# A change to a kernel

A Trainium2 kernel in Tile for eight cores. Each change is traced through the code before it is run; then its result is given, and at the end why.

## The inputs

From the reference program:

~~~python
kernel_name = 'mk_sandwich_d1_jaxref_r8_fd0450'
~~~

The reference program's inputs, by name, type and shape, before any split over the cores:

~~~text
L0_attn_hidden_states: bfloat16 [2, 512, 512]
L0_attn_in_proj_w: bfloat16 [18560, 512]
L0_attn_conv_w: bfloat16 [10240, 1, 4]
L0_attn_conv_b: bfloat16 [10240]
L0_attn_dt_bias: bfloat16 [128]
L0_attn_D: bfloat16 [128]
L0_attn_norm_w: bfloat16 [8192]
L0_attn_out_proj_w: bfloat16 [512, 8192]
L0_ffn_w1: bfloat16 [1376, 512]
L0_ffn_w3: bfloat16 [1376, 512]
L0_ffn_w2: bfloat16 [512, 1376]
L0_ffn_lora_A1: bfloat16 [16, 512]
L0_ffn_lora_B1: bfloat16 [1376, 16]
L0_ffn_lora_A3: bfloat16 [16, 512]
L0_ffn_lora_B3: bfloat16 [1376, 16]
L0_ffn_lora_A2: bfloat16 [16, 1376]
L0_ffn_lora_B2: bfloat16 [512, 16]
~~~

## The kernel

This version passes the check below.

~~~python
import concourse.bass as bass
from concourse import mybir
from concourse.kernels.custom_comms.mesh import tile_mesh_allgather_device, tile_mesh_alltoall_device
BF = mybir.dt.bfloat16
F32 = mybir.dt.float32
I32 = mybir.dt.int32
ALU = mybir.AluOpType
ACT = mybir.ActivationFunctionType
ALL8 = ("core_a", "core_b", "hbm")
GROUPS = [list(range(8))]
EPS = 1e-5
def input_shard_spec():
    return {
        "L0_attn_dt_bias": (ALL8,),
        "L0_attn_D": (ALL8,),
        "L0_attn_norm_w": (ALL8,),
        "L0_attn_out_proj_w": (None, ALL8),
    }
def kernel(tc, ins, outs):
    with tc.manual_schedule():
        body(tc, ins, outs)
def body(tc, ins, outs):
    nc = tc.nc
    V, S, G, PE, SP = nc.vector, nc.scalar, nc.gpsimd, nc.tensor, nc.sync
    hs = ins["L0_attn_hidden_states"].rearrange("b s d -> (b s) d")
    win = ins["L0_attn_in_proj_w"]
    convw = ins["L0_attn_conv_w"].rearrange("c o k -> c (o k)")
    convb = ins["L0_attn_conv_b"]
    wo = ins["L0_attn_out_proj_w"]
    w1, w3, w2 = ins["L0_ffn_w1"], ins["L0_ffn_w3"], ins["L0_ffn_w2"]
    out = outs[0].rearrange("b s d -> (b s) d")
    pid_sp = SP.partition_id()
    pid_g = G.partition_id()
    pid_v = V.partition_id()
    with tc.sbuf_pool(name="con", bufs=1) as con, tc.sbuf_pool(name="wk", bufs=2) as wk, \
            tc.psum_pool(name="ps", bufs=1) as ps:
        def bank(shape, dt=F32):
            return ps.tile(shape, dt, name="bk", tag="bk", bufs=8)
        def h2k(shape, dt=BF, name="h2"):
            return wk.tile(shape, dt, name=name, tag="h2", bufs=8)
        S.preload_act_table_set("natural_log_exp_and_others")
        xr = con.tile([128, 8, 512], BF, name="xr", tag="xr")
        hs_t = hs.rearrange("(t p) d -> p t d", p=128)
        for i in range(4):
            (SP if i < 2 else S).dma_start(out=xr[:, 2 * i:2 * i + 2, :], in_=hs_t[:, 2 * i:2 * i + 2, :])
        ident = con.tile([128, 128], BF, name="ident")
        tri = con.tile([128, 128], BF, name="tri")
        tri32 = con.tile([128, 128], F32, name="tri32")
        trigt = con.tile([128, 128], BF, name="trigt")
        ones32 = con.tile([128, 128], F32, name="ones32")
        iot = con.tile([128, 128], I32, name="iot")
        V.memset(ident[:], 1.0)
        V.memset(tri[:], 1.0)
        V.memset(trigt[:], 1.0)
        V.memset(ones32[:], 1.0)
        eps_t = con.tile([128, 1], F32, name="eps_t")
        V.memset(eps_t[:], EPS)
        nh = con.tile([128, 1], F32, name="nh")
        V.memset(nh[:], -0.5)
        G.affine_select(out=ident[:], in_=ident[:], pattern=[[-1, 128]], compare_op=ALU.is_equal, fill=0.0, base=0, channel_multiplier=1)
        G.affine_select(out=tri[:], in_=tri[:], pattern=[[1, 128]], compare_op=ALU.is_ge, fill=0.0, base=0, channel_multiplier=-1)
        G.affine_select(out=trigt[:], in_=trigt[:], pattern=[[-1, 128]], compare_op=ALU.is_ge, fill=0.0, base=-1, channel_multiplier=1)
        G.iota(iot[:], pattern=[[1, 128]], base=1, channel_multiplier=0)
        V.tensor_copy(tri32[:], tri[:])
        aneg = con.tile([128, 16], F32, name="aneg")
        V.tensor_scalar(aneg[:], iot[:, bass.ds(pid_v * 16, 16)], -1.0, None, op0=ALU.mult)
        wdt = con.tile([128, 4, 16], BF, name="wdt")
        wbc = con.tile([128, 2, 4, 128], BF, name="wbc")
        wx = con.tile([128, 2, 4, 512], BF, name="wx", tag="wx")
        wg = con.tile([128, 2, 4, 512], BF, name="wg", tag="wg")
        woT = con.tile([128, 8, 512], BF, name="woT")
        w1T = con.tile([128, 4, 1376], BF, name="w1T")
        w3T = con.tile([128, 4, 1376], BF, name="w3T")
        w2T = con.tile([128, 11, 512], BF, name="w2T")
        a1s = con.tile([128, 4, 16], BF, name="a1s")
        a3s = con.tile([128, 4, 16], BF, name="a3s")
        a2s = con.tile([128, 11, 16], BF, name="a2s")
        cw = con.tile([128, 10, 4], BF, name="cw")
        cb = con.tile([128, 10], BF, name="cb")
        dtb = con.tile([128, 16], BF, name="dtb")
        dd = con.tile([128, 16], BF, name="dd")
        nw = con.tile([128, 8], BF, name="nw")
        bcat = con.tile([128, 11, 32], BF, name="bcat")
        b2s = con.tile([128, 4, 16], BF, name="b2s")
        x_own = [con.tile([64, 512], BF, name="x_own%d" % b) for b in range(2)]
        TR = SP.dma_start_transpose
        with nc.allow_non_contiguous_dma(reason="small params"):
            G.dma_start(out=cw[:, 0:8, :], in_=convw[bass.ds(pid_g * 1024, 1024), :].rearrange("(c p) k -> p c k", p=128))
            G.dma_start(out=cw[:, 8, :], in_=convw[bass.ds(pid_g * 128 + 8192, 128), :])
            G.dma_start(out=cw[:, 9, :], in_=convw[bass.ds(pid_g * 128 + 9216, 128), :])
            G.dma_start(out=cb[:, 0:8], in_=convb[bass.ds(pid_g * 1024, 1024)].rearrange("(c p) -> p c", p=128))
            G.dma_start(out=cb[:, 8:9], in_=convb[bass.ds(pid_g * 128 + 8192, 128)].unsqueeze(1))
            G.dma_start(out=cb[:, 9:10], in_=convb[bass.ds(pid_g * 128 + 9216, 128)].unsqueeze(1))
            TR(out=wdt[:], in_=win[bass.ds(pid_sp * 16 + 18432, 16), :])
            SP.dma_start(out=dtb[:], in_=ins["L0_attn_dt_bias"][:].unsqueeze(0).to_broadcast([128, 16]))
            TR(out=wbc[:, 0], in_=win[bass.ds(pid_sp * 128 + 16384, 128), :])
            TR(out=wbc[:, 1], in_=win[bass.ds(pid_sp * 128 + 17408, 128), :])
            for i in range(2):
                TR(out=wx[:, i], in_=win[bass.ds(pid_sp * 1024 + 8192 + 512 * i, 512), :])
            for i in range(2):
                TR(out=wg[:, i], in_=win[bass.ds(pid_sp * 1024 + 512 * i, 512), :])
            SP.dma_start(out=dd[:], in_=ins["L0_attn_D"][:].unsqueeze(0).to_broadcast([128, 16]))
            SP.dma_start(out=nw[:], in_=ins["L0_attn_norm_w"].rearrange("(k p) -> p k", p=128))
            TR(out=woT[:], in_=wo[:])
            TR(out=w1T[:], in_=w1[:])
            TR(out=w3T[:], in_=w3[:])
            TR(out=w2T[:, 0:10, :], in_=w2[:, 0:1280])
            TR(out=w2T[:, 10:11, :], in_=w2[:, 1248:1376])
            TR(out=a1s[:], in_=ins["L0_ffn_lora_A1"][:])
            TR(out=a3s[:], in_=ins["L0_ffn_lora_A3"][:])
            TR(out=a2s[:, 0:10, :], in_=ins["L0_ffn_lora_A2"][:, 0:1280])
            TR(out=a2s[:, 10:11, :], in_=ins["L0_ffn_lora_A2"][:, 1248:1376])
            for o, nm in ((0, "L0_ffn_lora_B1"), (16, "L0_ffn_lora_B3")):
                SP.dma_start(out=bcat[:, 0:10, o:o + 16], in_=ins[nm][0:1280, :].rearrange("(j p) r -> p j r", p=128))
                SP.dma_start(out=bcat[:, 10, o:o + 16], in_=ins[nm][1248:1376, :])
            SP.dma_start(out=b2s[:], in_=ins["L0_ffn_lora_B2"].rearrange("(j p) r -> p j r", p=128))
            for b in range(2):
                for c in range(4):
                    SP.dma_start(out=x_own[b][16 * c:16 * c + 16, :], in_=hs[bass.ds(pid_sp * 16 + (b * 512 + c * 128), 16), :])
        hT = con.tile([128, 4, 1024], BF, name="hT")
        def ln_pair(i):
            mv = wk.tile([128, 2, 2], F32, name="mvp")
            for j in range(2):
                st = wk.tile([128, 6], F32, name="st")
                V.bn_stats(st[:], xr[:, 2 * i + j, :])
                V.bn_aggr(mv[:, j, :], st[:])
            rs = wk.tile([128, 2], F32, name="rsp")
            S.activation(rs[:], mv[:, :, 1], ACT.Ln, bias=eps_t[:])
            S.activation(rs[:], rs[:], ACT.Exp, scale=-0.5)
            for j in range(2):
                t = 2 * i + j
                xn = h2k([128, 512], name="xn")
                V.tensor_scalar(xn[:], xr[:, t, :], mv[:, j, 0:1], rs[:, j:j + 1], op0=ALU.subtract, op1=ALU.mult)
                pt = bank([128, 4, 128], BF)
                for k in range(4):
                    PE.transpose(pt[:, k, :], xn[:, k * 128:(k + 1) * 128], ident[:])
                S.copy(hT[:, :, t * 128:(t + 1) * 128], pt[:])
        dt = con.tile([128, 8, 16], F32, name="dt")
        dA = con.tile([128, 8, 16], F32, name="dA")
        ee = con.tile([128, 3, 8, 16], F32, name="ee")
        def dt_a(b):
            bs = slice(b * 4, b * 4 + 4)
            pdt = bank([128, 4, 16])
            for t in range(4):
                for k in range(4):
                    PE.matmul(pdt[:, t, :], lhsT=hT[:, k, (b * 4 + t) * 128:(b * 4 + t + 1) * 128], rhs=wdt[:, k, :], start=(k == 0), stop=(k == 3))
            z = wk.tile([128, 4, 16], F32, name="z")
            V.tensor_tensor(z[:], pdt[:], dtb[:].unsqueeze(1).to_broadcast([128, 4, 16]), op=ALU.add)
            az = wk.tile([128, 4, 16], F32, name="az")
            V.scalar_tensor_tensor(az[:], z[:], -1.0, z[:], op0=ALU.mult, op1=ALU.max)
            S.activation(az[:], az[:], ACT.Exp, scale=-1.0)
            S.activation(az[:], az[:], ACT.Ln, bias=1.0)
            V.scalar_tensor_tensor(dt[:, bs], z[:], 0.0, az[:], op0=ALU.max, op1=ALU.add)
            V.tensor_scalar(dt[:, bs], dt[:, bs], 0.001, 100.0, op0=ALU.max, op1=ALU.min)
            V.tensor_tensor(dA[:, bs], dt[:, bs], aneg[:].unsqueeze(1).to_broadcast([128, 4, 16]), op=ALU.mult)
        def dt_b(b):
            bs = slice(b * 4, b * 4 + 4)
            pcs = bank([128, 2, 64])
            dAf = dA[:, bs].rearrange("p t h -> p (t h)")
            PE.matmul(pcs[:, 0, :], lhsT=tri32[:], rhs=dAf, start=True, stop=True)
            PE.matmul(pcs[:, 1, :], lhsT=ones32[:], rhs=dAf, start=True, stop=True)
            cs = wk.tile([128, 2, 64], F32, name="cs")
            V.tensor_copy(cs[:], pcs[:])
            S.activation(ee[:, 0:2, bs], cs[:].rearrange("p a (t h) -> p a t h", h=16), ACT.Exp)
            dif = wk.tile([128, 4, 16], F32, name="dif")
            V.tensor_tensor(dif[:].rearrange("p t h -> p (t h)"), cs[:, 1, :], cs[:, 0, :], op=ALU.subtract)
            S.activation(ee[:, 2, bs], dif[:], ACT.Exp)
            V.tensor_tensor(ee[:, 2, bs], ee[:, 2, bs], dt[:, bs], op=ALU.mult)
        Rt, Lt = {}, {}
        def rmat(t, eng):
            for q in range(2):
                R = wk.tile([128, 8, 128], BF, name="R", bufs=3)
                Rt[t, q] = R
                if eng is V:
                    for h in range(8):
                        V.tensor_scalar(R[:, h, :], tri[:], dA[:, t, q * 8 + h:q * 8 + h + 1], None, op0=ALU.mult)
                else:
                    G.tensor_tensor(R[:], tri[:].unsqueeze(1).to_broadcast([128, 8, 128]),
                                    dA[:, t, q * 8:q * 8 + 8].unsqueeze(2).to_broadcast([128, 8, 128]), op=ALU.mult)
        def seg(t, q):
            if q == 0:
                Lt[t] = wk.tile([128, 16, 128], BF, name="L", bufs=5)
            pg = bank([128, 4, 128])
            PE.matmul(pg[:].rearrange("p h l -> p (h l)"), lhsT=trigt[:], rhs=Rt[t, q // 2][:, (q % 2) * 4:(q % 2) * 4 + 4, :], start=True, stop=True)
            S.activation(Lt[t][:, q * 4:q * 4 + 4, :], pg[:], ACT.Exp)
        acc = {}
        P4 = [con.tile([128, 516], BF, name="P%d" % i) for i in range(4)]
        pctr = [0]
        Pof = {}
        def proj(b, ct):
            pp = bank([128, 512])
            for k in range(4):
                w = wbc[:, ct - 8, k, :] if ct >= 8 else wx[:, ct // 4, k, (ct % 4) * 128:(ct % 4 + 1) * 128]
                PE.matmul(pp[:], lhsT=w, rhs=hT[:, k, b * 512:(b + 1) * 512], start=(k == 0), stop=(k == 3))
            P = P4[pctr[0] % 4]
            pctr[0] += 1
            S.copy(P[:, 4:516], pp[:])
            Pof[b, ct] = P
        def conv(b, ct):
            P = Pof[b, ct]
            if ct >= 8:
                if ct == 8:
                    acc[b, 'bc'] = wk.tile([128, 2, 512], BF, name="accbc", bufs=1)
                a = acc[b, 'bc'][:, ct - 8, :]
            else:
                acc[b, ct] = wk.tile([128, 512], BF, name="acc", bufs=9)
                a = acc[b, ct][:]
            V.tensor_scalar(a, P[:, 4:516], cwf[:, ct, 3:4], cbf[:, ct:ct + 1], op0=ALU.mult, op1=ALU.add)
            for k in range(3):
                tm = wk.tile([128, 512], BF, name="tm", bufs=2)
                V.tensor_scalar(tm[:], P[:, 1 + k:513 + k], cwf[:, ct, k:k + 1], None, op0=ALU.mult)
                V.tensor_tensor(a, a, tm[:], op=ALU.add)
        bcT, btok, xtok, sg = {}, {}, {}, {}
        def bc_silu(b):
            bcT[b] = wk.tile([128, 2, 512], BF, name="bcT")
            btok[b] = wk.tile([128, 4, 128], BF, name="btok")
            S.activation(bcT[b][:], acc[b, 'bc'][:], ACT.Silu)
            pt = bank([128, 4, 128], BF)
            for t in range(4):
                PE.transpose(pt[:, t, :], bcT[b][:, 0, t * 128:(t + 1) * 128], ident[:])
            V.tensor_copy(btok[b][:], pt[:])
        def xT(b, i):
            if i == 0:
                xtok[b] = con.tile([128, 4, 1024], BF, name="xtok%d" % b, tag=("xtok", "wx")[b])
            pt = bank([128, 4, 2, 128], BF)
            for j in range(2):
                for t in range(4):
                    PE.transpose(pt[:, t, j, :], acc[b, 2 * i + j][:, t * 128:(t + 1) * 128], ident[:])
            S.activation(xtok[b][:, :, i * 256:(i + 1) * 256], pt[:].rearrange("p t j c -> p t (j c)"), ACT.Silu)
        def gate(t, j):
            if j == 0:
                sg[t] = wk.tile([128, 1024], BF, name="sg", bufs=5)
            pp = bank([128, 512])
            for k in range(4):
                PE.matmul(pp[:], lhsT=hT[:, k, t * 128:(t + 1) * 128], rhs=wg[:, j, k, :], start=(k == 0), stop=(k == 3))
            S.activation(sg[t][:, j * 512:(j + 1) * 512], pp[:], ACT.Silu)
        DI = con.tile([128, 16, 128], BF, name="DI")
        def make_di():
            G.tensor_tensor(DI[:], ident[:].unsqueeze(1).to_broadcast([128, 16, 128]),
                            dd[:].unsqueeze(2).to_broadcast([128, 16, 128]), op=ALU.mult)
        xd, xw, tm2, prev, ygs, ygTs, sss = {}, {}, {}, {}, {}, {}, {}
        def s1(b, c):
            t = b * 4 + c
            tk = slice(c * 128, (c + 1) * 128)
            pcb = bank([128, 128])
            PE.matmul(pcb[:], lhsT=bcT[b][:, 0, tk], rhs=bcT[b][:, 1, tk], start=True, stop=True)
            cbm = wk.tile([128, 128], BF, name="cbm")
            V.tensor_tensor(cbm[:], pcb[:], tri[:], op=ALU.mult)
            V.tensor_tensor(Lt[t][:], Lt[t][:], cbm[:].unsqueeze(1).to_broadcast([128, 16, 128]), op=ALU.mult)
            xt = xtok[b][:, c, :].rearrange("p (h d) -> p h d", d=64)
            if c < 3:
                xw[t] = h2k([128, 16, 64], name="xw")
                G.tensor_tensor(xw[t][:], xt, ee[:, 2, t, :].unsqueeze(2).to_broadcast([128, 16, 64]), op=ALU.mult)
            xd[t] = h2k([128, 16, 64], name="xd")
            G.tensor_tensor(xd[t][:], xt, dt[:, t, :].unsqueeze(2).to_broadcast([128, 16, 64]), op=ALU.mult)
        def stt(b, c):
            t = b * 4 + c
            np_ = wk.tile([128, 1024], BF, name="prev", bufs=3)
            if c > 0:
                tm2 = h2k([128, 16, 64], name="tm2")
                G.tensor_tensor(tm2[:], prev[t - 1][:].rearrange("p (h d) -> p h d", d=64),
                                ee[:, 1, t, :].unsqueeze(2).to_broadcast([128, 16, 64]), op=ALU.mult)
                tm2f = tm2[:].rearrange("p h d -> p (h d)")
            xwf = xw[t][:].rearrange("p h d -> p (h d)")
            for j in range(2):
                sl = slice(j * 512, (j + 1) * 512)
                pst = bank([128, 512])
                PE.matmul(pst[:], lhsT=btok[b][:, c, :], rhs=xwf[:, sl], start=True, stop=True)
                if c == 0:
                    S.copy(np_[:, sl], pst[:])
                else:
                    V.tensor_tensor(np_[:, sl], pst[:], tm2f[:, sl], op=ALU.add)
            prev[t] = np_
        pys, pos = {}, {}
        def s2(b, c):
            t = b * 4 + c
            tk = slice(c * 128, (c + 1) * 128)
            for j in range(2):
                if c > 0:
                    po = bank([128, 512])
                    PE.matmul(po[:], lhsT=bcT[b][:, 1, tk], rhs=prev[t - 1][:, j * 512:(j + 1) * 512], start=True, stop=True)
                    pos[t, j] = po
            for j in range(2):
                py = bank([128, 512])
                for i in range(8):
                    h = j * 8 + i
                    o = py[:, i * 64:(i + 1) * 64]
                    PE.matmul(o, lhsT=DI[:, h, :], rhs=xtok[b][:, c, h * 64:(h + 1) * 64], start=True, stop=False)
                    PE.matmul(o, lhsT=Lt[t][:, h, :], rhs=xd[t][:, h, :], start=False, stop=True)
                pys[t, j] = py
        def s3(b, c):
            t = b * 4 + c
            yg = h2k([128, 1024], name="yg")
            ygs[t] = yg
            t1 = h2k([128, 16, 64], name="t1") if c > 0 else None
            for j in range(2):
                if c > 0:
                    V.tensor_tensor(t1[:, j * 8:j * 8 + 8, :], pos[t, j][:].rearrange("p (h d) -> p h d", d=64),
                                    ee[:, 0, t, j * 8:j * 8 + 8].unsqueeze(2).to_broadcast([128, 8, 64]), op=ALU.mult)
            for j in range(2):
                sl = slice(j * 512, (j + 1) * 512)
                if c > 0:
                    V.tensor_tensor(yg[:, sl], pys[t, j][:], t1[:, j * 8:j * 8 + 8, :].rearrange("p h d -> p (h d)"), op=ALU.add)
                else:
                    V.tensor_tensor(yg[:, sl], pys[t, j][:], sg[t][:, sl], op=ALU.mult)
            if c > 0:
                V.tensor_tensor(yg[:], yg[:], sg[t][:], op=ALU.mult)
        def s4(b, c):
            t = b * 4 + c
            yg = ygs[t]
            pt = bank([128, 8, 128], BF)
            for k in range(8):
                PE.transpose(pt[:, k, :], yg[:, k * 128:(k + 1) * 128], ident[:])
            sq = h2k([128, 1024], name="sq")
            ss = wk.tile([128, 1], F32, name="ss")
            S.activation(sq[:], yg[:], ACT.Square, accum_out=ss[:])
            ygT = h2k([128, 8, 128], name="ygT")
            ygTs[t] = ygT
            S.copy(ygT[:], pt[:])
            r1 = wk.tile([128, 1], F32, name="r1", bufs=3)
            sss[t] = r1
            V.tensor_scalar(r1[:], ss[:], 1.0 / 1024.0, EPS, op0=ALU.mult, op1=ALU.add)
            G.tensor_tensor(r1[:], r1[:], nh[:], op=ALU.pow)
        def s5(b, c):
            t = b * 4 + c
            pout = bank([128, 512])
            for k in range(8):
                PE.matmul(pout[:], lhsT=ygTs[t][:, k, :], rhs=woT[:, k, :], start=(k == 0), stop=(k == 7))
            part = wk.tile([128, 512], BF, name="part", bufs=2)
            S.activation(part[:], pout[:], ACT.Copy, scale=sss[t][:, 0:1])
            o = recv[64 * b + 16 * c:64 * b + 16 * c + 16]
            cc.remote_dma_broadcast_einops(o, part[:], remote_sem=cc.sems[b], rearrange="R (S p) f -> S p R f")
        aT = con.tile([128, 2, 4, 128], BF, name="aT")
        a2T = con.tile([128, 11, 128], BF, name="a2T")
        bT = con.tile([128, 1408], BF, name="bT")
        b2T = con.tile([128, 512], BF, name="b2T")
        def prep0():
            G.memset(aT[:], 0.0)
            G.memset(a2T[:], 0.0)
            G.memset(bT[:], 0.0)
            G.memset(b2T[:], 0.0)
        def prep1():
            for k in range(8):
                V.tensor_scalar(woT[:, k, :], woT[:, k, :], nwf[:, k:k + 1], None, op0=ALU.mult)
        def prep2():
            V.tensor_copy(aT[:, 0, :, 0:16], a1s[:])
            V.tensor_copy(aT[:, 1, :, 16:32], a3s[:])
            V.tensor_copy(a2T[:, :, 0:16], a2s[:])
            for j0 in range(0, 11, 6):
                n = min(6, 11 - j0)
                pt = bank([32, 6, 128], BF)
                for j in range(n):
                    PE.transpose(pt[:, j, :], bcat[:, j0 + j, :], ident[:])
                V.tensor_scalar(bT[0:32, j0 * 128:(j0 + n) * 128], pt[:, 0:n, :].rearrange("p j c -> p (j c)"), 2.0, None, op0=ALU.mult)
            pt = bank([16, 4, 128], BF)
            for j in range(4):
                PE.transpose(pt[:, j, :], b2s[:, j, :], ident[:])
            V.tensor_scalar(b2T[0:16, :], pt[:].rearrange("p j c -> p (j c)"), 2.0, None, op0=ALU.mult)
        F = {}
        def rstd_small(src):
            st = wk.tile([64, 6], F32, name="st6")
            V.bn_stats(st[:], src)
            mv = wk.tile([64, 2], F32, name="mv6")
            V.bn_aggr(mv[:], st[:])
            rs = wk.tile([64, 1], F32, name="rs6")
            V.tensor_scalar(rs[:], mv[:, 1:2], EPS, None, op0=ALU.add)
            G.tensor_tensor(rs[:], rs[:], nh[0:64], op=ALU.pow)
            return mv, rs
        def f0(b):
            cc.wait_inc(cc.sems[b], 64, acquire=[recv[64 * b:64 * b + 64]])
            po = bank([64, 512])
            for r in range(8):
                PE.matmul(po[:], lhsT=ident[64 * b:64 * b + 64, 64 * b:64 * b + 64], rhs=recv[64 * b:64 * b + 64, r, :], start=(r == 0), stop=(r == 7))
            mv, rs = rstd_small(po[:])
            x1 = wk.tile([64, 512], F32, name="x1")
            V.tensor_scalar(x1[:], po[:], mv[:, 0:1], rs[:, 0:1], op0=ALU.subtract, op1=ALU.mult)
            V.tensor_tensor(x1[:], x1[:], x_own[b][:], op=ALU.add)
            mv, rs = rstd_small(x1[:])
            hn = h2k([64, 512], name="hn")
            V.tensor_scalar(hn[:], x1[:], mv[:, 0:1], rs[:, 0:1], op0=ALU.subtract, op1=ALU.mult)
            F[b, 'x1'], F[b, 'hn'] = x1, hn
        def f1(b):
            pt = bank([128, 4, 64], BF)
            for k in range(4):
                PE.transpose(pt[:, k, :], F[b, 'hn'][:, k * 128:(k + 1) * 128], ident[0:64, 0:64])
            h2T = wk.tile([128, 4, 64], BF, name="h2T")
            V.tensor_copy(h2T[:], pt[:])
            pu = bank([128, 2, 64])
            for m in range(2):
                for k in range(4):
                    PE.matmul(pu[:, m, :], lhsT=aT[:, m, k, :], rhs=h2T[:, k, :], start=(k == 0), stop=(k == 3))
            u = wk.tile([128, 2, 64], BF, name="u")
            V.tensor_copy(u[:], pu[:])
            F[b, 'h2T'], F[b, 'u'] = h2T, u
        def f2(b, i):
            j0 = i * 4
            n = min(4, 11 - j0)
            h2T, u = F[b, 'h2T'], F[b, 'u']
            if i == 0:
                F[b, 'g'] = h2k([128, 11, 64], name="g")
            g = F[b, 'g']
            pf = bank([128, 2, 4, 64])
            for m, wT in ((0, w1T), (1, w3T)):
                for j in range(j0, j0 + n):
                    c0 = min(j * 128, 1248)
                    o = pf[:, m, j - j0, :]
                    for k in range(4):
                        PE.matmul(o, lhsT=wT[:, k, c0:c0 + 128], rhs=h2T[:, k, :], start=(k == 0), stop=False)
                    PE.matmul(o, lhsT=bT[:, j * 128:(j + 1) * 128], rhs=u[:, m, :], start=False, stop=True)
            sl = wk.tile([128, 4, 64], BF, name="sl")
            S.activation(sl[:, 0:n, :], pf[:, 0, 0:n, :], ACT.Silu)
            V.tensor_tensor(g[:, j0:j0 + n, :], pf[:, 1, 0:n, :], sl[:, 0:n, :], op=ALU.mult)
            if i == 2:
                V.memset(g[0:32, 10, :], 0.0)
        def f3(b):
            g = F[b, 'g']
            pf2 = bank([64, 512])
            for j in range(11):
                PE.matmul(pf2[:], lhsT=g[:, j, :], rhs=w2T[:, j, :], start=(j == 0), stop=False)
            pv = bank([128, 64])
            for j in range(11):
                PE.matmul(pv[:], lhsT=a2T[:, j, :], rhs=g[:, j, :], start=(j == 0), stop=(j == 10))
            vv = wk.tile([128, 64], BF, name="vv")
            V.tensor_copy(vv[:], pv[:])
            PE.matmul(pf2[:], lhsT=vv[:], rhs=b2T[:], start=False, stop=True)
            F[b, 'pf2'] = pf2
        def f4(b):
            pf2 = F[b, 'pf2']
            mv, rs = rstd_small(pf2[:])
            ln2 = h2k([64, 512], F32, name="ln2")
            V.tensor_scalar(ln2[:], pf2[:], mv[:, 0:1], rs[:, 0:1], op0=ALU.subtract, op1=ALU.mult)
            fin = h2k([64, 512], name="fin")
            V.tensor_tensor(fin[:], ln2[:], F[b, 'x1'][:], op=ALU.add)
            cc.remote_dma_broadcast_einops(every[64 * b:64 * b + 64], fin[:], remote_sem=cc.sems[2 + b], repeat="R p f -> S p R f")
        def f5(b):
            cc.wait_inc(cc.sems[2 + b], 16, acquire=[every[64 * b:64 * b + 64]])
            ov = out.rearrange("(b c r p) d -> b c p r d", b=2, c=4, r=8)
            for c in range(4):
                SP.dma_start(out=ov[b, c], in_=every[64 * b + 16 * c:64 * b + 16 * c + 16])
        cwf = con.tile([128, 10, 4], F32, name="cwf")
        cbf = con.tile([128, 10], F32, name="cbf")
        nwf = con.tile([128, 8], F32, name="nwf")
        for p_ in P4:
            V.memset(p_[:, 0:4], 0.0)
        ln_pair(0)
        ln_pair(1)
        V.tensor_copy(cwf[:], cw[:])
        V.tensor_copy(cbf[:], cb[:])
        dt_a(0)
        proj(0, 8)
        proj(0, 9)
        rmat(0, V)
        rmat(1, G)
        conv(0, 8)
        dt_b(0)
        proj(0, 0)
        conv(0, 9)
        seg(0, 0)
        seg(0, 1)
        ln_pair(2)
        seg(0, 2)
        seg(0, 3)
        proj(0, 1)
        rmat(2, G)
        conv(0, 0)
        ln_pair(3)
        proj(0, 2)
        conv(0, 1)
        for q in range(4):
            seg(1, q)
        dt_a(1)
        proj(0, 3)
        conv(0, 2)
        rmat(3, G)
        dt_b(1)
        proj(0, 4)
        conv(0, 3)
        for q in range(4):
            seg(2, q)
        proj(0, 5)
        conv(0, 4)
        proj(0, 6)
        conv(0, 5)
        for q in range(4):
            seg(3, q)
        proj(0, 7)
        prep0()
        make_di()
        bc_silu(0)
        gate(0, 0)
        xT(0, 0)
        gate(0, 1)
        conv(0, 6)
        xT(0, 1)
        gate(1, 0)
        conv(0, 7)
        xT(0, 2)
        gate(1, 1)
        gate(2, 0)
        xT(0, 3)
        gate(2, 1)
        gate(3, 0)
        gate(3, 1)
        recv = con.tile([128, 8, 512], BF, name="recv", tag="xr")
        every = con.tile([128, 8, 512], BF, name="every")
        with tc.collective(replica_groups=GROUPS, shared_outs=[recv[:], every[:]], sems=4) as cc:
            V.tensor_copy(nwf[:], nw[:])
            def A1(i):
                todo = [lambda: (rmat(4, G), proj(1, 8)), lambda: (conv(1, 8), proj(1, 9)), lambda: (conv(1, 9), [seg(4, q) for q in range(4)]),
                        lambda: (proj(1, 0), rmat(5, G)), lambda: (conv(1, 0), proj(1, 1)), lambda: (conv(1, 1), [seg(5, q) for q in range(4)]),
                        lambda: (proj(1, 2), rmat(6, G)), lambda: (conv(1, 2), proj(1, 3)), lambda: (conv(1, 3), [seg(6, q) for q in range(4)]),
                        lambda: (proj(1, 4), rmat(7, G)), lambda: (conv(1, 4), proj(1, 5)), lambda: (conv(1, 5), proj(1, 6)),
                        lambda: conv(1, 6), lambda: (proj(1, 7), conv(1, 7)), lambda: [seg(7, q) for q in range(4)],
                        lambda: (bc_silu(1), xT(1, 0)), lambda: gate(4, 0),
                        lambda: (xT(1, 1), gate(4, 1)), lambda: gate(5, 0), lambda: (xT(1, 2), gate(5, 1)),
                        lambda: gate(6, 0), lambda: (gate(6, 1), xT(1, 3)), lambda: (gate(7, 0), gate(7, 1))]
                if i < len(todo):
                    todo[i]()
            def B(b):
                yield s1(b, 0)
                yield s1(b, 1)
                yield stt(b, 0)
                yield s2(b, 0)
                yield s3(b, 0)
                yield s1(b, 2)
                yield stt(b, 1)
                yield s2(b, 1)
                yield s4(b, 0)
                yield s3(b, 1)
                yield s5(b, 0)
                yield s1(b, 3)
                yield stt(b, 2)
                yield s2(b, 2)
                yield s4(b, 1)
                yield s3(b, 2)
                yield s5(b, 1)
                yield s2(b, 3)
                yield s4(b, 2)
                yield s3(b, 3)
                yield s5(b, 2)
                yield s4(b, 3)
                yield s5(b, 3)
            for i, _ in enumerate(B(0)):
                A1(i)
                if i == 7:
                    prep1()
                if i == 12:
                    prep2()
            for i, _ in enumerate(B(1)):
                if i == 3:
                    f0(0)
                if i == 6:
                    f1(0)
                if i in (8, 10, 12):
                    f2(0, (i - 8) // 2)
                if i == 15:
                    f3(0)
                if i == 17:
                    f4(0)
                if i == 22:
                    f5(0)
            f0(1)
            f1(1)
            for i in range(3):
                f2(1, i)
            f3(1)
            f4(1)
            f5(1)
~~~

## The check

Each version is built for the chip and then run in the instruction-level simulator with its race detector on. The run must end, and the outputs must be finite and agree with the reference within bounds. A version can fail by a data race, a semaphore race, a deadlock, NaN or inf, wrong values, a read of memory that it has not written, or a refusal by the build. The simulator fills memory that was never written with NaN and refuses most reads of bytes that still belong to an earlier tile. Tile gives a tile its slot at its first write; tiles of one tag take their slots in the order in which the code first writes them, while other ready work may be reordered; a deadlock over slots is found when the kernel is built.

## Change 1, to the kernel above

~~~diff
--- before.py
+++ after.py
@@ -29,20 +29,19 @@
     wo = ins["L0_attn_out_proj_w"]
     w1, w3, w2 = ins["L0_ffn_w1"], ins["L0_ffn_w3"], ins["L0_ffn_w2"]
     out = outs[0].rearrange("b s d -> (b s) d")
-    pid_sp = SP.partition_id()
-    pid_g = G.partition_id()
-    pid_v = V.partition_id()
     with tc.sbuf_pool(name="con", bufs=1) as con, tc.sbuf_pool(name="wk", bufs=2) as wk, \
             tc.psum_pool(name="ps", bufs=1) as ps:
         def bank(shape, dt=F32):
             return ps.tile(shape, dt, name="bk", tag="bk", bufs=8)
         def h2k(shape, dt=BF, name="h2"):
             return wk.tile(shape, dt, name=name, tag="h2", bufs=8)
-        S.preload_act_table_set("natural_log_exp_and_others")
         xr = con.tile([128, 8, 512], BF, name="xr", tag="xr")
         hs_t = hs.rearrange("(t p) d -> p t d", p=128)
         for i in range(4):
-            (SP if i < 2 else S).dma_start(out=xr[:, 2 * i:2 * i + 2, :], in_=hs_t[:, 2 * i:2 * i + 2, :])
+            (SP if i % 2 == 0 else S).dma_start(out=xr[:, i, :], in_=hs_t[:, i, :])
+        pid_sp = SP.partition_id()
+        S.preload_act_table_set("natural_log_exp_and_others")
+        S.dma_start(out=xr[:, 4:8, :], in_=hs_t[:, 4:8, :])
         ident = con.tile([128, 128], BF, name="ident")
         tri = con.tile([128, 128], BF, name="tri")
         tri32 = con.tile([128, 128], F32, name="tri32")
@@ -62,6 +61,8 @@
         G.affine_select(out=trigt[:], in_=trigt[:], pattern=[[-1, 128]], compare_op=ALU.is_ge, fill=0.0, base=-1, channel_multiplier=1)
         G.iota(iot[:], pattern=[[1, 128]], base=1, channel_multiplier=0)
         V.tensor_copy(tri32[:], tri[:])
+        pid_g = G.partition_id()
+        pid_v = V.partition_id()
         aneg = con.tile([128, 16], F32, name="aneg")
         V.tensor_scalar(aneg[:], iot[:, bass.ds(pid_v * 16, 16)], -1.0, None, op0=ALU.mult)
         wdt = con.tile([128, 4, 16], BF, name="wdt")
@@ -183,53 +184,60 @@
             pg = bank([128, 4, 128])
             PE.matmul(pg[:].rearrange("p h l -> p (h l)"), lhsT=trigt[:], rhs=Rt[t, q // 2][:, (q % 2) * 4:(q % 2) * 4 + 4, :], start=True, stop=True)
             S.activation(Lt[t][:, q * 4:q * 4 + 4, :], pg[:], ACT.Exp)
-        acc = {}
-        P4 = [con.tile([128, 516], BF, name="P%d" % i) for i in range(4)]
+        NP = 6
+        Pb = [con.tile([128, 516], BF, name="P%d" % i) for i in range(NP)]
         pctr = [0]
-        Pof = {}
+        Pof, accbc, axs = {}, {}, {}
+        dg = con.tile([128, 8, 3, 128], BF, name="dg")
+        def make_dg():
+            for ct in range(8):
+                G.tensor_tensor(dg[:, ct], ident[:].unsqueeze(1).to_broadcast([128, 3, 128]),
+                                cw[:, ct, 0:3].unsqueeze(2).to_broadcast([128, 3, 128]), op=ALU.mult)
         def proj(b, ct):
             pp = bank([128, 512])
             for k in range(4):
                 w = wbc[:, ct - 8, k, :] if ct >= 8 else wx[:, ct // 4, k, (ct % 4) * 128:(ct % 4 + 1) * 128]
                 PE.matmul(pp[:], lhsT=w, rhs=hT[:, k, b * 512:(b + 1) * 512], start=(k == 0), stop=(k == 3))
-            P = P4[pctr[0] % 4]
+            P = Pb[pctr[0] % NP]
             pctr[0] += 1
             S.copy(P[:, 4:516], pp[:])
             Pof[b, ct] = P
-        def conv(b, ct):
+            if ct < 8:
+                a = wk.tile([128, 512], BF, name="ax", bufs=NP)
+                V.tensor_scalar(a[:], P[:, 4:516], cwf[:, ct, 3:4], cbf[:, ct:ct + 1], op0=ALU.mult, op1=ALU.add)
+                axs[b, ct] = a
+        def convbc(b, ct):
             P = Pof[b, ct]
-            if ct >= 8:
-                if ct == 8:
-                    acc[b, 'bc'] = wk.tile([128, 2, 512], BF, name="accbc", bufs=1)
-                a = acc[b, 'bc'][:, ct - 8, :]
-            else:
-                acc[b, ct] = wk.tile([128, 512], BF, name="acc", bufs=9)
-                a = acc[b, ct][:]
+            if ct == 8:
+                accbc[b] = wk.tile([128, 2, 512], BF, name="accbc", bufs=1)
+            a = accbc[b][:, ct - 8, :]
             V.tensor_scalar(a, P[:, 4:516], cwf[:, ct, 3:4], cbf[:, ct:ct + 1], op0=ALU.mult, op1=ALU.add)
             for k in range(3):
-                tm = wk.tile([128, 512], BF, name="tm", bufs=2)
+                tm = wk.tile([128, 512], BF, name="tm", bufs=1)
                 V.tensor_scalar(tm[:], P[:, 1 + k:513 + k], cwf[:, ct, k:k + 1], None, op0=ALU.mult)
                 V.tensor_tensor(a, a, tm[:], op=ALU.add)
         bcT, btok, xtok, sg = {}, {}, {}, {}
         def bc_silu(b):
             bcT[b] = wk.tile([128, 2, 512], BF, name="bcT")
             btok[b] = wk.tile([128, 4, 128], BF, name="btok")
-            S.activation(bcT[b][:], acc[b, 'bc'][:], ACT.Silu)
+            S.activation(bcT[b][:], accbc[b][:], ACT.Silu)
             pt = bank([128, 4, 128], BF)
             for t in range(4):
                 PE.transpose(pt[:, t, :], bcT[b][:, 0, t * 128:(t + 1) * 128], ident[:])
             V.tensor_copy(btok[b][:], pt[:])
-        def xT(b, i):
-            if i == 0:
+        def xT(b, ct):
+            if ct == 0:
                 xtok[b] = con.tile([128, 4, 1024], BF, name="xtok%d" % b, tag=("xtok", "wx")[b])
-            pt = bank([128, 4, 2, 128], BF)
-            for j in range(2):
-                for t in range(4):
-                    PE.transpose(pt[:, t, j, :], acc[b, 2 * i + j][:, t * 128:(t + 1) * 128], ident[:])
-            S.activation(xtok[b][:, :, i * 256:(i + 1) * 256], pt[:].rearrange("p t j c -> p t (j c)"), ACT.Silu)
+            pt = bank([128, 4, 128])
+            P = Pof[b, ct]
+            for t in range(4):
+                for k in range(3):
+                    PE.matmul(pt[:, t, :], lhsT=P[:, 1 + k + t * 128:129 + k + t * 128], rhs=dg[:, ct, k, :], start=(k == 0), stop=False)
+                PE.matmul(pt[:, t, :], lhsT=axs[b, ct][:, t * 128:(t + 1) * 128], rhs=ident[:], start=False, stop=True)
+            S.activation(xtok[b][:, :, ct * 128:(ct + 1) * 128], pt[:], ACT.Silu)
         def gate(t, j):
             if j == 0:
-                sg[t] = wk.tile([128, 1024], BF, name="sg", bufs=5)
+                sg[t] = wk.tile([128, 1024], BF, name="sg", bufs=4)
             pp = bank([128, 512])
             for k in range(4):
                 PE.matmul(pp[:], lhsT=hT[:, k, t * 128:(t + 1) * 128], rhs=wg[:, j, k, :], start=(k == 0), stop=(k == 3))
@@ -440,80 +448,70 @@
         cwf = con.tile([128, 10, 4], F32, name="cwf")
         cbf = con.tile([128, 10], F32, name="cbf")
         nwf = con.tile([128, 8], F32, name="nwf")
-        for p_ in P4:
+        for p_ in Pb:
             V.memset(p_[:, 0:4], 0.0)
         ln_pair(0)
         ln_pair(1)
         V.tensor_copy(cwf[:], cw[:])
         V.tensor_copy(cbf[:], cb[:])
         dt_a(0)
+        make_dg()
         proj(0, 8)
         proj(0, 9)
         rmat(0, V)
-        rmat(1, G)
-        conv(0, 8)
-        dt_b(0)
         proj(0, 0)
-        conv(0, 9)
         seg(0, 0)
         seg(0, 1)
-        ln_pair(2)
+        proj(0, 1)
+        rmat(1, G)
         seg(0, 2)
         seg(0, 3)
-        proj(0, 1)
-        rmat(2, G)
-        conv(0, 0)
-        ln_pair(3)
+        convbc(0, 8)
+        ln_pair(2)
         proj(0, 2)
-        conv(0, 1)
+        convbc(0, 9)
+        dt_b(0)
         for q in range(4):
             seg(1, q)
+        ln_pair(3)
+        proj(0, 3)
+        rmat(2, V)
+        rmat(3, G)
         dt_a(1)
-        proj(0, 3)
-        conv(0, 2)
-        rmat(3, G)
-        dt_b(1)
         proj(0, 4)
-        conv(0, 3)
         for q in range(4):
             seg(2, q)
+        dt_b(1)
         proj(0, 5)
-        conv(0, 4)
-        proj(0, 6)
-        conv(0, 5)
         for q in range(4):
             seg(3, q)
+        prep0()
+        bc_silu(0)
+        xT(0, 0)
+        xT(0, 1)
+        proj(0, 6)
+        xT(0, 2)
         proj(0, 7)
-        prep0()
+        for i in range(3, 8):
+            xT(0, i)
         make_di()
-        bc_silu(0)
         gate(0, 0)
-        xT(0, 0)
         gate(0, 1)
-        conv(0, 6)
-        xT(0, 1)
         gate(1, 0)
-        conv(0, 7)
-        xT(0, 2)
         gate(1, 1)
-        gate(2, 0)
-        xT(0, 3)
-        gate(2, 1)
-        gate(3, 0)
-        gate(3, 1)
         recv = con.tile([128, 8, 512], BF, name="recv", tag="xr")
         every = con.tile([128, 8, 512], BF, name="every")
         with tc.collective(replica_groups=GROUPS, shared_outs=[recv[:], every[:]], sems=4) as cc:
             V.tensor_copy(nwf[:], nw[:])
             def A1(i):
-                todo = [lambda: (rmat(4, G), proj(1, 8)), lambda: (conv(1, 8), proj(1, 9)), lambda: (conv(1, 9), [seg(4, q) for q in range(4)]),
-                        lambda: (proj(1, 0), rmat(5, G)), lambda: (conv(1, 0), proj(1, 1)), lambda: (conv(1, 1), [seg(5, q) for q in range(4)]),
-                        lambda: (proj(1, 2), rmat(6, G)), lambda: (conv(1, 2), proj(1, 3)), lambda: (conv(1, 3), [seg(6, q) for q in range(4)]),
-                        lambda: (proj(1, 4), rmat(7, G)), lambda: (conv(1, 4), proj(1, 5)), lambda: (conv(1, 5), proj(1, 6)),
-                        lambda: conv(1, 6), lambda: (proj(1, 7), conv(1, 7)), lambda: [seg(7, q) for q in range(4)],
-                        lambda: (bc_silu(1), xT(1, 0)), lambda: gate(4, 0),
-                        lambda: (xT(1, 1), gate(4, 1)), lambda: gate(5, 0), lambda: (xT(1, 2), gate(5, 1)),
-                        lambda: gate(6, 0), lambda: (gate(6, 1), xT(1, 3)), lambda: (gate(7, 0), gate(7, 1))]
+                todo = [lambda: gate(2, 0), lambda: gate(2, 1), lambda: (gate(3, 0), rmat(4, G)), lambda: (gate(3, 1), proj(1, 8)),
+                        lambda: (convbc(1, 8), proj(1, 9)), lambda: (convbc(1, 9), [seg(4, q) for q in range(4)]),
+                        lambda: (rmat(5, G), proj(1, 0)), lambda: (proj(1, 1),), lambda: [seg(5, q) for q in range(4)],
+                        lambda: (proj(1, 2), rmat(6, G)), lambda: proj(1, 3), lambda: proj(1, 4),
+                        lambda: ([seg(6, q) for q in range(4)], rmat(7, G)), lambda: proj(1, 5), lambda: [seg(7, q) for q in range(4)],
+                        lambda: (bc_silu(1), xT(1, 0), xT(1, 1)), lambda: (proj(1, 6), xT(1, 2)),
+                        lambda: (proj(1, 7), xT(1, 3)), lambda: (xT(1, 4), xT(1, 5)), lambda: (xT(1, 6), xT(1, 7)),
+                        lambda: (gate(4, 0), gate(4, 1)), lambda: (gate(5, 0), gate(5, 1)), lambda: gate(6, 0), ]
                 if i < len(todo):
                     todo[i]()
             def B(b):
@@ -547,6 +545,8 @@
                 if i == 12:
                     prep2()
             for i, _ in enumerate(B(1)):
+                if i < 3:
+                    gate((6, 7, 7)[i], (1, 0, 1)[i])
                 if i == 3:
                     f0(0)
                 if i == 6:
~~~

### Trace

1. The diff, hunk by hunk.
   - Loads: `xr` tiles 0..3 come by one DMA each on SP/S and tiles 4..7 by one S DMA. The `partition_id` calls and the table preload move.
   - `P4` becomes `Pb` with 6 buffers. `dg` [128,8,3,128] BF is new, as is `make_dg` on G.
   - `proj` also writes `ax` (6 slots) for ct < 8. `convbc` keeps only ct 8 and 9, and `tm` drops to 1 slot.
   - `xT(b, ct)` now handles one channel tile: 16 matmuls into one fp32 bank. `sg` goes from 5 to 4 slots.
   - The prologue order, the `todo` list, and three gates in `B(1)` change. Tag "wx" still serves both `wx` and `xtok[1]`.

2. Loads. `for i in range(4)` covers `xr[:, 0..3, :]` and the extra DMA covers `4:8`, so all eight tiles are written before `ln_pair(0..3)`. `pid_sp` is set before the first `bass.ds(pid_sp ...)`, `pid_g` before the G parameter loads, and `pid_v` just before `aneg`. Every name precedes its use.

3. Does the new convolution compute the same sum? The old tap k multiplied `P[:, 1 + k:513 + k]` by `cwf[:, ct, k]`. The new lhsT is `P[:, 1 + k + t * 128:129 + k + t * 128]` against a diagonal of `cw[:, ct, k]`, giving out[token, channel]. At t=3, k=2 the slice is 387:515, inside 516. Tap 3 plus bias sits in `axs` and is added through `ident`. The pad columns 0:4 are zeroed for all six buffers. The values agree up to rounding.

4. PSUM flags. `pt` is 4*128*4 = 2048 bytes, one bank. Each t opens with `start=(k == 0)`, clearing the bank's bits. The Trainium skill's PSUM page says such a clear harms only another group still open. Group t has already issued its last matmul before t+1 opens, and matmuls complete in program order, so finished sums keep their data.

5. `make_dg` on G: all operands are SBUF. `cw` was loaded by the G DMAs and `ident` by `affine_select`. Output and both broadcasts are [128,3,128], so the operands are legal.

6. Rotation of `Pb`. proj(0,8), (0,9), (0,0)..(0,3) take P0..P5. (0,4) takes P0 after `convbc(0, 8)`, and (0,5) takes P1 after `convbc(0, 9)`. (0,6) takes P2 after `xT(0, 0)`, and (0,7) takes P3 after `xT(0, 1)`. Batch 1 starts at counter 10, so P4: (1,8) P4, (1,9) P5, (1,0)..(1,3) P0..P3, (1,4) P4, (1,5) P5, (1,6) P0 after `xT(1, 0)`, (1,7) P1 after `xT(1, 1)`. No overwritten reader.

7. `ax` slots: (0,0)..(0,5) fill six, and (0,6) takes the slot that `xT(0, 0)` freed. Likewise (1,6) waits for `xT(1, 0)`. `sg` with 4: sg[4] comes at A1(20), after `s3(0, 0)` at i=4; sg[7] comes in B(1) at i=1, after `s3(0, 3)` at i=19. Both are covered.

8. `R`, 3 slots. `rmat(2, V)` and `rmat(3, G)` need four, so R(3,1) waits for seg(2,0) and seg(2,1), which appear later in the code. Only G waits; the PE and S work of those segs needs nothing from G's blocked instruction. A release later in the code is therefore survivable when it lies on another engine with no return path. The same test must be applied to other tags.

9. Space, since it is tight. The con tiles before sum to 118,564 bytes: weights and `hT` and `xr`, `every`, `xtok0` and so on. The wk tiles sum to about 91,068: h2 16,384, L 20,480, sg 10,240, acc 9,216, R and prev 6,144 each, and the rest. Together that is 209,632. Added: dg 6,144, two P 2,064, ax 6,144. Removed: acc 9,216, one tm 1,024, one sg 2,048. The net is +2,064, total 211,696. Rounding small tiles to 32 bytes adds about 620, giving about 212,320 against about 212,800. It fits narrowly.

10. Tag "wx". `xtok[b] = con.tile(..., tag=("xtok", "wx")[b])`: `xtok[1]` takes the only "wx" slot (con has bufs=1), at its first write, the `S.activation` of `xT(1, 0)`. That write needs `wx` released, so every reader must be done. `proj` reads `wx[:, ct // 4, k, ...]` for ct < 8. Before, `proj(1, 7)` was at todo[13] and `xT(1, 0)` at todo[15]. Now `xT(1, 0)` is at todo[15], `proj(1, 6)` at [16], `proj(1, 7)` at [17]. Two readers follow the tile that evicts `wx`.

11. Can PE still reach `proj(1, 7)` while S stands at that activation? The body runs under `tc.manual_schedule()`, so each engine's order is taken as code order. Banks claimed from there, of 8:
   - `xT(1, 0)` pt: 1. `xT(1, 1)` pt: 2. Both are drained by S.
   - i=16, `s5(0, 1)` pout: 3, drained by S (`part`).
   - `proj(1, 6)` pp: 4, drained by `S.copy`. `xT(1, 2)` pt: 5, drained by S.
   - i=17, `s2(0, 3)`: po twice, 6 and 7; py: 8 and 9. They are drained by V in `s3(0, 3)` at i=19.
   - `proj(1, 7)` pp: 10.

   The ninth bank needs a release. Banks 1..5 wait for S, behind the blocked activation; banks 6..8 wait for s3, which needs the ninth. S waits for the release of `wx`, which waits for `proj(1, 7)`, which waits for a bank from S. Unlike step 8, this cycle closes.

12. Could reordering escape? If S ran `part` and the `proj(1, 6)` copy ahead of the blocked activation, banks would come free and the cycle would open. Manual scheduling makes that unlikely, though how it orders work is not printed. Could the old bytes be read instead, as a race? The release depends on all accessors of `wx`, including these later matmuls, so the write is held rather than let through.

13. Remaining places. `L` with 5 slots: L5 at A1(8) after `s2(0, 0)`, L7 at A1(14) after `s2(0, 2)`. `accbc` with one slot: `bc_silu(0)` precedes `convbc(1, 8)`. `recv` reuses `xr` after all four `ln_pair` calls. All three are ordered.

14. Weighing: arithmetic, buffers and space hold. The single fault is the "wx" slot, wanted by `xT(1, 0)` while `proj(1, 6)` and `proj(1, 7)` still need its old tenant. The forecast is a deadlock over slots, found when the kernel is built.

Verdict before the run: it deadlocks (chance of passing: 9 in 100).

### Result

The version deadlocked.

~~~text
concourse.bass_interp.DeadlockException: Deadlock detected!
Tile xtok1_1240 (needed by I-1258, InstActivation from kernel.py::237) is waiting for a slot of tag 'wx' of pool 'con' (bufs=1); all of that tag's slots are held by wx_141.
Tile bk_1336 (needed by I-1337, InstMatmult from kernel.py::296) is waiting for a slot of tag 'bk' (without tag= or offset=, a tile's tag is its name) of pool 'ps' (bufs=8); all of that tag's slots are held by bk_1241, bk_1259, bk_1277, bk_1289, bk_1297, bk_1315, bk_1317, bk_1319.
If the tiles on a line above must be live at the same time, raise bufs= for their tag or give some of them another tag.
Core 0, ins I-1276, InstActivation from kernel.py::237 deadlocked waiting for instruction I-1258, InstActivation from kernel.py::237 to start in instruction I-1276
Core 0, ins I-1287, InstActivation from kernel.py::338 deadlocked waiting for instruction I-1276, InstActivation from kernel.py::237 to start in instruction I-1287
Core 0, ins I-1288, InstRemoteDMABroadcastHostgenTriggerAnt from kernel.py::340 deadlocked waiting for instruction I-1287, InstActivation from kernel.py::338 to complete in instruction I-1288
Core 0, ins I-1294, InstTensorCopy from kernel.py::203 deadlocked waiting for instruction I-1287, InstActivation from kernel.py::338 to start in instruction I-1294
Core 0, ins I-1296, InstTensorScalarPtr from kernel.py::207 deadlocked waiting for instruction I-1294, InstTensorCopy from kernel.py::203 to complete in instruction I-1296
Core 0, ins I-1314, InstActivation from kernel.py::237 deadlocked waiting for instruction I-1294, InstTensorCopy from kernel.py::203 to start in instruction I-1314
Core 0, ins I-1338, InstMatmult from kernel.py::297 deadlocked waiting for instruction I-1337, InstMatmult from kernel.py::296 to start in instruction I-1338
Core 0, ins I-1339, InstMatmult from kernel.py::296 deadlocked waiting for instruction I-1338, InstMatmult from kernel.py::297 to start in instruction I-1339
[cut]
~~~

## Trying a fix

Steps 10 and 11 found it: xtok1_1240, written by I-1258, waits on wx_141; bk_1336 for I-1337 is the ninth bank. Halving `wx` and `xtok` by channel lets each new half follow its own readers; more `Pb` and `ax` buffers exceed step 9's space.

~~~diff
--- before.py
+++ after.py
@@ -68,5 +68,5 @@
         wdt = con.tile([128, 4, 16], BF, name="wdt")
         wbc = con.tile([128, 2, 4, 128], BF, name="wbc")
-        wx = con.tile([128, 2, 4, 512], BF, name="wx", tag="wx")
+        wx = [con.tile([128, 4, 512], BF, name="wx%d" % i, tag="wx%d" % i) for i in range(2)]
         wg = con.tile([128, 2, 4, 512], BF, name="wg", tag="wg")
         woT = con.tile([128, 8, 512], BF, name="woT")
@@ -98,5 +98,5 @@
             TR(out=wbc[:, 1], in_=win[bass.ds(pid_sp * 128 + 17408, 128), :])
             for i in range(2):
-                TR(out=wx[:, i], in_=win[bass.ds(pid_sp * 1024 + 8192 + 512 * i, 512), :])
+                TR(out=wx[i][:], in_=win[bass.ds(pid_sp * 1024 + 8192 + 512 * i, 512), :])
             for i in range(2):
                 TR(out=wg[:, i], in_=win[bass.ds(pid_sp * 1024 + 512 * i, 512), :])
@@ -197,5 +197,5 @@
             pp = bank([128, 512])
             for k in range(4):
-                w = wbc[:, ct - 8, k, :] if ct >= 8 else wx[:, ct // 4, k, (ct % 4) * 128:(ct % 4 + 1) * 128]
+                w = wbc[:, ct - 8, k, :] if ct >= 8 else wx[ct // 4][:, k, (ct % 4) * 128:(ct % 4 + 1) * 128]
                 PE.matmul(pp[:], lhsT=w, rhs=hT[:, k, b * 512:(b + 1) * 512], start=(k == 0), stop=(k == 3))
             P = Pb[pctr[0] % NP]
@@ -227,6 +227,7 @@
             V.tensor_copy(btok[b][:], pt[:])
         def xT(b, ct):
-            if ct == 0:
-                xtok[b] = con.tile([128, 4, 1024], BF, name="xtok%d" % b, tag=("xtok", "wx")[b])
+            hf = ct // 4
+            if ct % 4 == 0:
+                xtok[b, hf] = con.tile([128, 4, 512], BF, name="xtok%d%d" % (b, hf), tag=("xtok%d", "wx%d")[b] % hf)
             pt = bank([128, 4, 128])
             P = Pof[b, ct]
@@ -235,5 +236,5 @@
                     PE.matmul(pt[:, t, :], lhsT=P[:, 1 + k + t * 128:129 + k + t * 128], rhs=dg[:, ct, k, :], start=(k == 0), stop=False)
                 PE.matmul(pt[:, t, :], lhsT=axs[b, ct][:, t * 128:(t + 1) * 128], rhs=ident[:], start=False, stop=True)
-            S.activation(xtok[b][:, :, ct * 128:(ct + 1) * 128], pt[:], ACT.Silu)
+            S.activation(xtok[b, hf][:, :, (ct % 4) * 128:(ct % 4 + 1) * 128], pt[:], ACT.Silu)
         def gate(t, j):
             if j == 0:
@@ -256,10 +257,12 @@
             V.tensor_tensor(cbm[:], pcb[:], tri[:], op=ALU.mult)
             V.tensor_tensor(Lt[t][:], Lt[t][:], cbm[:].unsqueeze(1).to_broadcast([128, 16, 128]), op=ALU.mult)
-            xt = xtok[b][:, c, :].rearrange("p (h d) -> p h d", d=64)
+            xt = [xtok[b, j][:, c, :].rearrange("p (h d) -> p h d", d=64) for j in range(2)]
             if c < 3:
                 xw[t] = h2k([128, 16, 64], name="xw")
-                G.tensor_tensor(xw[t][:], xt, ee[:, 2, t, :].unsqueeze(2).to_broadcast([128, 16, 64]), op=ALU.mult)
+                for j in range(2):
+                    G.tensor_tensor(xw[t][:, j * 8:j * 8 + 8, :], xt[j], ee[:, 2, t, j * 8:j * 8 + 8].unsqueeze(2).to_broadcast([128, 8, 64]), op=ALU.mult)
             xd[t] = h2k([128, 16, 64], name="xd")
-            G.tensor_tensor(xd[t][:], xt, dt[:, t, :].unsqueeze(2).to_broadcast([128, 16, 64]), op=ALU.mult)
+            for j in range(2):
+                G.tensor_tensor(xd[t][:, j * 8:j * 8 + 8, :], xt[j], dt[:, t, j * 8:j * 8 + 8].unsqueeze(2).to_broadcast([128, 8, 64]), op=ALU.mult)
         def stt(b, c):
             t = b * 4 + c
@@ -294,5 +297,5 @@
                     h = j * 8 + i
                     o = py[:, i * 64:(i + 1) * 64]
-                    PE.matmul(o, lhsT=DI[:, h, :], rhs=xtok[b][:, c, h * 64:(h + 1) * 64], start=True, stop=False)
+                    PE.matmul(o, lhsT=DI[:, h, :], rhs=xtok[b, j][:, c, i * 64:(i + 1) * 64], start=True, stop=False)
                     PE.matmul(o, lhsT=Lt[t][:, h, :], rhs=xd[t][:, h, :], start=False, stop=True)
                 pys[t, j] = py
~~~

`xT(1, 0)` at todo[15] now needs only the half last read by `proj(1, 3)` at todo[10]; `xT(1, 4)` at todo[18] follows `proj(1, 7)` at todo[17]. Two halves of 4,096 bytes keep the space total. Heads 0 to 7 and 8 to 15 split exactly at channel 512. S can drain its banks again. The remaining risk is a race or slot cycle in the second batch, which the first run never reached. Chance of passing: 86 in 100.

The patched version passed the check.

The run confirms that the halved tags cure the fault, with all outputs in bounds; the patched version was not run on a chip. It keeps the change's order and adds none. It gives up the single G multiply for each of `xw` and `xd`, now two instructions each. One phrase of the forecast is false: "the second batch, which the first run never reached". I-1258 belongs to `xT(1, 0)`, itself work of that batch.

## Why change 1 failed

The message shows a tile waiting for its tag's one slot. Tile releases such a slot only after every reader of the old tenant, those later in the code included. In the first kernel `proj(1, 7)` stood at todo[13], ahead of `xT(1, 0)` at todo[15], so the one slot of tag "wx" was free of readers in time.

On a chip. The build stops while the instructions are being ordered, so no program exists and nothing reaches a chip.

The trace in hindsight. Steps 10 and 11 decided it.

Step 11 errs in "banks 6..8 wait for s3, which needs the ninth": the first reads in `s3` take `pos[t, j]` and then `pys[t, 0]`, none from the ninth bank. V more likely stands behind I-1296, the `ax` write of `proj(1, 6)`, which waits for the copy on S.

Step 9 holds on a recount: with one slot each for the shared tags "xr" and "wx", the first kernel has 209,632 bytes and the failing version 211,696 before padding. The patched version has the same total, and it was built.

Step 12 guessed at S's order, which the start waits in the message settle.

To carry over. When a change moves work that first writes a tile sharing a one-slot tag, check that every reader of the old tenant comes earlier in the code. If one does not, follow each engine's order and the PSUM banks to see whether that reader can still run.
